# A change to a kernel

A Trainium2 kernel in Tile for eight cores. Each change is traced through the code before it is run; then its result is given, and at the end why.

## The inputs

From the reference program:

~~~python
kernel_name = 'mk_cond_seq_d2_seqx_r4_610567'
~~~

The reference program's inputs, by name, type and shape, before any split over the cores:

~~~text
x: bfloat16 [8, 256, 288]
cond_1152: bfloat16 [8, 288]
L0_cond_qkv_w: bfloat16 [288, 864]
L0_cond_qkv_b: bfloat16 [864]
L0_cond_proj_w: bfloat16 [288, 288]
L0_cond_proj_b: bfloat16 [288]
L0_cond_fc1_w: bfloat16 [288, 1152]
L0_cond_fc1_b: bfloat16 [1152]
L0_cond_fc2_w: bfloat16 [1152, 288]
L0_cond_fc2_b: bfloat16 [288]
L0_cond_ada_w: bfloat16 [288, 1728]
L0_cond_ada_b: bfloat16 [1728]
L1_cond_g1: bfloat16 [1]
L1_cond_g2: bfloat16 [1]
L1_cond_qkv_w: bfloat16 [864, 288]
L1_cond_qkv_b: bfloat16 [864]
L1_cond_qg: bfloat16 [1]
L1_cond_kg: bfloat16 [1]
L1_cond_proj_w: bfloat16 [288, 288]
L1_cond_proj_b: bfloat16 [288]
L1_cond_fc1_w: bfloat16 [1152, 288]
L1_cond_fc1_b: bfloat16 [1152]
L1_cond_fc2_w: bfloat16 [288, 1152]
L1_cond_fc2_b: bfloat16 [288]
L1_cond_ada_w: bfloat16 [1728, 288]
L1_cond_ada_b: bfloat16 [1728]
~~~

## The kernel

This version passes the check below.

~~~python
import math
import concourse.tile as tile
import concourse.bass as bass
from concourse import mybir
from concourse.masks import make_identity
dt = mybir.dt
A = mybir.ActivationFunctionType
O = mybir.AluOpType
X = mybir.AxisListType.X
BF = dt.bfloat16
F32 = dt.float32
D = 288
H = 16
DH = 18
GROUPS = [list(range(8))]
def input_shard_spec():
    b = ("core_a", "core_b", "hbm")
    return {
        "x": (b, None, None),
        "L1_cond_qkv_w": (b, None),
        "L1_cond_proj_w": (b, None),
        "L1_cond_ada_w": (b, None),
        "L1_cond_ada_b": (b,),
    }
def view(base, *dims):
    return bass.AP(tensor=base.tensor, offset=base.offset, ap=[list(base.ap[0])] + [list(d) for d in dims])
def kernel(tc, ins, outs):
    nc = tc.nc
    V, S, T, G = nc.vector, nc.scalar, nc.tensor, nc.gpsimd
    def tables(name):
        return tc.issue_after(tc.keep_in_program_order(S.preload_act_table_set(name)).ins)
    KC = (96, 96, 97)
    with tc.sbuf_pool(name="cst", bufs=1) as cst, \
         tc.sbuf_pool(name="wts", bufs=1) as wts, \
         tc.sbuf_pool(name="act", bufs=1) as act, \
         tc.sbuf_pool(name="tmp", bufs=3) as tmp, \
         tc.tile_pool(name="drm", bufs=1, space=bass.MemoryType.DRAM) as drm, \
         tc.psum_pool(name="pb", bufs=2) as pb, \
         tc.psum_pool(name="pm", bufs=2) as pm, \
         tc.psum_pool(name="pv", bufs=2) as pv:
        xbf = act.tile([128, 2, D], BF, name="xbf")
        xv = ins["x"][0].rearrange("(m b f u) d -> b m f (u d)", m=8, b=2, f=8)
        for b in range(2):
            nc.sync.dma_start(out=xbf[64 * b:64 * b + 64].rearrange("p u d -> p (u d)"), in_=xv[b])
        call = cst.tile([8, D], BF, name="call")
        nc.sync.dma_start(out=call[:], in_=ins["cond_1152"][:, :])
        dpid = V.partition_id()
        def rows96(t, src, lo=0, hi=None, eng=nc.sync):
            eng.dma_start(out=t[0:96, :, lo:hi], in_=src.rearrange("(c p) d -> p c d", p=96)[:, :, lo:hi])
        def row(dst, src, eng=nc.sync):
            eng.dma_start(out=dst, in_=src[:].unsqueeze(0))
        wqkv0 = wts.tile([97, 3, 3 * D + 16], BF, name="wqkv0")
        G.memset(wqkv0[:, :, 3 * D:], 0.0)
        rows96(wqkv0, ins["L0_cond_qkv_w"], 0, 3 * D, nc.scalar)
        ada0 = wts.tile([97, 3, 6 * D], BF, name="ada0")
        rows96(ada0, ins["L0_cond_ada_w"], 0, 2 * D)
        row(wqkv0[96:97, 2, 0:3 * D], ins["L0_cond_qkv_b"], nc.scalar)
        row(ada0[96:97, 2, :], ins["L0_cond_ada_b"])
        sq_ = wts.tile([108, D], BF, name="sq_")
        nc.sync.dma_start(out=sq_[:], in_=ins["L1_cond_qkv_w"][:, :])
        sp_ = wts.tile([36, D], BF, name="sp_")
        nc.sync.dma_start(out=sp_[:], in_=ins["L1_cond_proj_w"][:, :])
        sa_ = wts.tile([108, 2, D], BF, name="sa_")
        nc.sync.dma_start(out=sa_[:], in_=ins["L1_cond_ada_w"].rearrange("(c p) d -> p c d", p=108))
        pid = nc.sync.partition_id()
        s1_ = wts.tile([128, 2, D], BF, name="s1_")
        nc.sync.dma_start(out=s1_[:, 0, :], in_=ins["L1_cond_fc1_w"][bass.ds(pid * 128, 128), :])
        nc.sync.dma_start(out=s1_[:, 1, :], in_=ins["L1_cond_fc1_w"][1024:1152, :])
        s2_ = wts.tile([96, 3, 2, 128], BF, name="s2_")
        f2v = ins["L1_cond_fc2_w"].rearrange("(c p) d -> p c d", p=96)
        nc.sync.dma_start(out=s2_[:, :, 0, :], in_=f2v[:, :, bass.ds(pid * 128, 128)])
        nc.sync.dma_start(out=s2_[:, :, 1, :], in_=f2v[:, :, 1024:1152])
        aT1 = wts.tile([97, 3, 216], BF, name="aT1")
        row(aT1[96:97, 2, :], ins["L1_cond_ada_b"])
        wp0 = wts.tile([72, 4, D], BF, name="wp0")
        wpv = ins["L0_cond_proj_w"].rearrange("(g f u d) n -> u g f d n", g=2, f=4, u=2)
        for c in range(4):
            nc.sync.dma_start(out=wp0[:, c, :], in_=wpv[c // 2, c % 2])
        bp0 = wts.tile([1, D], BF, name="bp0")
        row(bp0[:], ins["L0_cond_proj_b"])
        rows96(ada0, ins["L0_cond_ada_w"], 2 * D, 6 * D)
        w10 = wts.tile([97, 3, 4 * D], BF, name="w10")
        rows96(w10, ins["L0_cond_fc1_w"], 0, 4 * D)
        row(w10[96:97, 2, :], ins["L0_cond_fc1_b"])
        w20 = wts.tile([128, 9, D], BF, name="w20")
        nc.sync.dma_start(out=w20[:], in_=ins["L0_cond_fc2_w"].rearrange("(c p) d -> p c d", p=128))
        b20 = wts.tile([1, D], BF, name="b20")
        row(b20[:], ins["L0_cond_fc2_b"])
        NR = 272
        wA = wts.tile([97, 8, 3, NR], BF, name="wA")
        for lo, n, nm in ((0, 108, "qkv"), (108, 128, "fc1"), (236, 36, "proj")):
            nc.sync.dma_start(out=wA[96:97, :, 2, lo:lo + n],
                              in_=ins["L1_cond_%s_b" % nm][0:8 * n].rearrange("(o r n) -> o r n", o=1, r=8))
        w18 = wts.tile([97, 3, 128], BF, name="w18")
        row(w18[96:97, 2, :], ins["L1_cond_fc1_b"][1024:1152])
        w2A = wts.tile([128, 8, D], BF, name="w2A")
        w28 = wts.tile([128, D], BF, name="w28")
        b21 = wts.tile([1, D], BF, name="b21")
        row(b21[:], ins["L1_cond_fc2_b"])
        gv = cst.tile([128, 4], BF, name="gv")
        for i, n in enumerate(("g1", "g2", "qg", "kg")):
            nc.sync.dma_start(out=gv[:, i:i + 1], in_=ins["L1_cond_" + n][:].unsqueeze(0).to_broadcast([128, 1]))
        S.preload_act_table_set("natural_log_exp_and_others")
        ident = cst.tile([128, 128], BF, name="ident")
        make_identity(nc, ident[:])
        epst = cst.tile([128, 1], F32, name="epst")
        V.memset(epst[:], 1e-6)
        ln256 = cst.tile([128, 1], F32, name="ln256")
        V.memset(ln256[:], 0.5 * math.log(65536.0))
        ones = cst.tile([96, 128], BF, name="ones")
        V.memset(ones[:], 1.0)
        ones128 = cst.tile([128, 1], BF, name="ones128")
        V.memset(ones128[:], 1.0)
        sel = cst.tile([128, 4, 16], BF, name="sel")
        V.memset(sel[:], 0.0)
        for j in range(4):
            V.memset(view(sel[32 * j:32 * j + DH, 0, j:j + 1], [20, 4]), 1.0)
        selT = cst.tile([16, 4, 128], BF, name="selT")
        oh = cst.tile([128, H, 8], BF, name="oh")
        nb = cst.tile([128, 128], BF, name="nb")
        for j in range(4):
            r = slice(32 * j, 32 * j + 32)
            G.tensor_copy(oh[r], ident[r, 32 * j:32 * j + 8].unsqueeze(1).to_broadcast([32, H, 8]))
        G.tensor_scalar(nb[:], oh[:].rearrange("p a m -> p (a m)"), -1.0, 1e30, O.add, O.mult)
        perm = cst.tile([128, 4, 128], BF, name="perm")
        for j in range(4):
            for r in range(4):
                s = j ^ r
                G.tensor_copy(view(perm[:, j, 64 * (s & 1) + 8 * (s >> 1):][:, 0:1], [16, 4], [1, 8]),
                              view(ident[:, 8 * r:8 * r + 1], [32, 4], [1, 8]))
        pt = pm.tile([96, 3, 8], BF, name="pm")
        for c in range(3):
            T.transpose(pt[:, c, :], call[:, 96 * c:96 * c + 96], ident[0:8, 0:8])
        e = cst.tile([96, 3, 8], F32, name="e")
        S.activation(e[:], pt[:], A.Exp, scale=-1.0)
        V.tensor_scalar(e[:], e[:], 1.0, None, O.add)
        V.reciprocal(e[:], e[:])
        scA = cst.tile([97, 3, 8], BF, name="scA")
        V.memset(scA[96:97], 1.0)
        V.tensor_tensor(scA[0:96], pt[:], e[:], O.mult)
        sc = cst.tile([97, 3], BF, name="sc")
        V.tensor_copy(sc[:].unsqueeze(2), scA[:, :, bass.ds(dpid, 1)])
        def ada_cols(w, mts, out):
            p = pm.tile([96, 18], F32, name="pm")
            for mt in mts:
                for c in range(3):
                    T.matmul(p[:, mt:mt + 1], lhsT=w[0:KC[c], c, mt * 96:(mt + 1) * 96], rhs=sc[0:KC[c], c:c + 1],
                             start=(c == 0), stop=(c == 2))
            V.tensor_copy(out[:, mts[0]:mts[-1] + 1], p[:, mts[0]:mts[-1] + 1])
        xr = act.tile([128, 2, D], F32, name="xr")
        V.tensor_copy(xr[:], xbf[:])
        def normed_T(layer, onep, shift):
            xn = tmp.tile([128, 2, D], BF, name="xn")
            hT = tmp.tile([97, 3, 256], BF, name="hT")
            V.memset(hT[96:97, 2, :], 1.0)
            pt = pm.tile([96, 3, 256], BF, name="pm")
            for t in range(2):
                st = tmp.tile([128, 6], F32, name="st")
                mv = tmp.tile([128, 2], F32, name="mv")
                rs = tmp.tile([128, 1], F32, name="rs")
                if layer == 0:
                    V.bn_stats(st[:], xr[:, t, :])
                    V.bn_aggr(mv[:], st[:])
                    S.activation(rs[:], mv[:, 1:2], A.Ln, bias=epst[:])
                    S.activation(rs[:], rs[:], A.Exp, scale=-0.5)
                    V.tensor_scalar(xn[:, t, :], xr[:, t, :], mv[:, 0:1], rs[:], O.subtract, O.mult)
                else:
                    sq = tmp.tile([128, D], F32, name="sq")
                    S.activation(sq[:], xr[:, t, :], A.Square, accum_out=rs[:])
                    V.tensor_scalar(rs[:], rs[:], 1e-24, None, O.max)
                    S.activation(rs[:], rs[:], A.Ln, scale=65536.0)
                    S.activation(rs[:], rs[:], A.Exp, scale=-0.5, bias=ln256[:])
                    V.tensor_scalar(xn[:, t, :], xr[:, t, :], rs[:], None, O.mult)
                for c in range(3):
                    T.transpose(pt[:, c, t * 128:(t + 1) * 128], xn[:, t, c * 96:(c + 1) * 96], ident[:])
            for c in range(3):
                if c == 1:
                    S.activation(hT[0:96, c, :], pt[:, c, :], A.Identity, scale=onep[:, c:c + 1], bias=shift[:, c:c + 1])
                else:
                    V.tensor_scalar(hT[0:96, c, :], pt[:, c, :], onep[:, c:c + 1], shift[:, c:c + 1], O.mult, O.add)
            return hT
        lall = cst.tile([128, 4, 16], F32, name="lall")
        def attn0(hT, wp, bp, safe=False):
            qkv = act.tile([128, 3, 4, 4, 64], BF, name="qkv0")
            n = 0
            for s in (1, 0, 2):
                p = pb.tile([128, 4, 4, 64], F32, name="pb")
                for a in range(4):
                    for c in range(3):
                        for jj in range(4):
                            o = s * D + (4 * a + jj) * DH
                            rhs = view(hT[0:KC[c], c, 64 * jj:64 * jj + 1], [-128 if jj & 2 else 128, 2],
                                       [-64 if jj & 1 else 64, 2], [1, 64])
                            T.matmul(p[32 * jj:32 * jj + 32, a], lhsT=wqkv0[0:KC[c], c, o:o + 32], rhs=rhs,
                                     start=(c == 0), stop=(c == 2))
                for r in range(4):
                    w = {0: 128, 2: 64}.get(r, 32)
                    for q in range(0, 128, w):
                        q2 = 32 * ((q // 32) ^ r)
                        o, i = qkv[q:q + w, s, :, r, :], p[q2:q2 + w, :, r, :]
                        if n % 2:
                            S.copy(o, i)
                        else:
                            V.tensor_copy(o, i)
                        n += 1
            def grp(s, rows, f):
                return view(qkv[rows, s, 0, 0, f:f + 1], [8, 128])
            if safe:
                mx = tmp.tile([128, 32], BF, name="mx")
                for f in range(8):
                    for j in range(4):
                        p = pb.tile([128, 128], F32, name="pb")
                        r = slice(32 * j, 32 * j + 8)
                        T.matmul(p[:], lhsT=oh[r].rearrange("p a m -> p (a m)"), rhs=nb[r], start=True, stop=False)
                        r = slice(32 * j, 32 * j + DH)
                        T.matmul(p[:], lhsT=grp(0, r, f), rhs=grp(1, r, f), start=False, stop=True)
                        V.tensor_reduce(mx[:, 4 * f + j:4 * f + j + 1], p[:], axis=X, op=O.max)
                pt = pm.tile([32, 128], BF, name="pm")
                T.transpose(pt[:], mx[:], ident[:])
                nmx = tmp.tile([32, 128], BF, name="nmx")
                V.tensor_scalar(nmx[:], pt[:], -1.0, None, O.mult)
            o = [pv.tile([128, 16, DH + 1], F32, name="pv") for _ in range(2)]
            pes = {}
            for ih in range(2):
                sp = [pb.tile([128, 2, 4, 128], F32, name="pb") for _ in range(2)]
                for j in range(4):
                    r = slice(32 * j, 32 * j + 8)
                    T.matmul(sp[j // 2][:, j % 2], lhsT=oh[r].rearrange("p a m -> p (a m)"),
                             rhs=nb[r].unsqueeze(1).to_broadcast([8, 4, 128]), start=True, stop=False)
                for i in range(4):
                    for j in range(4):
                        r = slice(32 * j, 32 * j + DH)
                        T.matmul(sp[j // 2][:, j % 2, i, :], lhsT=grp(1, r, 4 * ih + i), rhs=grp(0, r, 4 * ih + i),
                                 start=False, stop=(i == 3 and not safe))
                if safe:
                    for i in range(4):
                        for j in range(4):
                            g = 16 * ih + 4 * i + j
                            T.matmul(sp[j // 2][:, j % 2, i, :], lhsT=ident[0:32, g:g + 1].to_broadcast([32, 128]), rhs=nmx[:],
                                     start=False, stop=(i == 3))
                for q in range(2):
                    pe = tmp.tile([128, 8, 128], BF, name="pe", bufs=4)
                    S.activation(pe[:], sp[q][:].rearrange("p a i c -> p (a i) c"), A.Exp, scale=DH ** -0.5)
                    pes[ih, q] = pe
            ve = act.tile([128, 8, 4, DH + 1], BF, name="ve")
            V.memset(ve[:, :, :, DH:DH + 1], 1.0)
            pt = pm.tile([128, 8, 4, 32], BF, name="pm")
            for i in range(8):
                T.transpose(pt[:, i].rearrange("p j d -> p (j d)"), grp(2, slice(0, 128), i), ident[:])
            V.tensor_copy(ve[:, :, :, 0:DH], pt[:, :, :, 0:DH])
            for ih in range(2):
                for q in range(2):
                    for jl in range(2):
                        for i in range(4):
                            T.matmul(o[q][:, jl * 8 + ih * 4 + i, :], lhsT=pes[ih, q][:, jl * 4 + i, :],
                                     rhs=ve[:, 4 * ih + i, 2 * q + jl, :], start=True, stop=True)
            at = tmp.tile([128, 2, 2, 8, DH], BF, name="at")
            for u in range(2):
                rc = tmp.tile([128, 2, 8, 1], F32, name="rc")
                ou = o[u][:].rearrange("p (b f) d -> p b f d", b=2)
                lu = lall[:, u].rearrange("p (b f o) -> p b f o", b=2, o=1)
                V.tensor_copy(lu, ou[:, :, :, DH:DH + 1])
                V.reciprocal(rc[:], lu)
                V.tensor_tensor(at[:, :, u], ou[:, :, :, 0:DH], rc[:].to_broadcast([128, 2, 8, DH]), O.mult)
            aT = tmp.tile([72, 4, 256], BF, name="aT0")
            pt = pm.tile([72, 4, 256], BF, name="pm")
            for b in range(2):
                for c in range(4):
                    T.transpose(pt[:, c, 128 * b:128 * b + 128],
                                at[:, b, c // 2, 4 * (c % 2):4 * (c % 2) + 4, :].rearrange("p f d -> p (f d)"),
                                perm[:, 2 * (c // 2) + b, :])
                (V.tensor_copy if b else S.copy)(aT[:, :, 128 * b:128 * b + 128], pt[:, :, 128 * b:128 * b + 128])
            for t in range(2):
                p = pv.tile([128, D], F32, name="pv")
                for c in range(4):
                    T.matmul(p[:], lhsT=aT[:, c, t * 128:(t + 1) * 128], rhs=wp[:, c, :], start=(c == 0), stop=False)
                T.matmul(p[:], lhsT=ones[0:1, :], rhs=bp[:], start=False, stop=True)
                V.tensor_tensor(xr[:, t, :], xr[:, t, :], p[:], O.add)
        def attn1(hT, wp, safe=False):
            qk = act.tile([128, 4, 2, 256], BF, name="qk")
            sq = act.tile([128, 4, 2, 256], BF, name="sqk")
            v = act.tile([128, 2, H, DH + 1], BF, name="v1")
            V.memset(v[:, :, :, DH:DH + 1], 1.0)
            for hf in range(2):
                for g in (2 * hf, 2 * hf + 1):
                    p = pm.tile([128, 2, 256], F32, name="pm")
                    for s in range(2):
                        for c in range(3):
                            for j in range(4):
                                o = s * D + (4 * g + j) * DH
                                T.matmul(p[32 * j:32 * j + 32, s, :], lhsT=wA[0:KC[c], o // 108, c, o % 108:o % 108 + 32],
                                         rhs=hT[0:KC[c], c, :], start=(c == 0), stop=(c == 2))
                    S.copy(qk[:, g], p[:])
                    V.tensor_tensor(sq[:, g], qk[:, g], qk[:, g], O.mult)
                p = pm.tile([16, 256], F32, name="pm")
                for i in range(4):
                    T.matmul(p[:], lhsT=sel[:, i, :], rhs=sq[:, 2 * hf + i // 2, i % 2, :], start=(i == 0), stop=(i == 3))
                rn = tmp.tile([16, 256], F32, name="rn")
                rnb = tmp.tile([16, 256], BF, name="rnb")
                V.tensor_scalar(rn[:], p[:], 1e-24, None, O.max)
                S.activation(rn[:], rn[:], A.Ln, scale=65536.0)
                S.activation(rnb[:], rn[:], A.Exp, scale=-0.5, bias=ln256[0:16, :])
                for g in (2 * hf, 2 * hf + 1):
                    p = pm.tile([128, 2, 256], F32, name="pm")
                    for s in range(2):
                        T.matmul(p[:, s, :], lhsT=selT[:, 2 * (g % 2) + s, :], rhs=rnb[:], start=True, stop=True)
                    V.tensor_tensor(qk[:, g], qk[:, g], p[:], O.mult)
            for t in range(2):
                p = pv.tile([128, D], F32, name="pv")
                for o in (576, 648, 756):
                    n = 108 - o % 108
                    for c in range(3):
                        T.matmul(p[:, o - 576:o - 576 + n], lhsT=hT[0:KC[c], c, t * 128:(t + 1) * 128],
                                 rhs=wA[0:KC[c], o // 108, c, o % 108:108], start=(c == 0), stop=(c == 2))
                V.tensor_copy(v[:, t, :, 0:DH], p[:].rearrange("p (h d) -> p h d", h=H))
            if safe:
                mx = tmp.tile([128, 2, H], BF, name="mx")
                V.tensor_scalar(qk[:, :, 0, :], qk[:, :, 0, :], gs[:, 2:3], None, O.mult)
                for h in range(H):
                    r = slice(32 * (h % 4), 32 * (h % 4) + DH)
                    p = pb.tile([128, 2, 512], F32, name="pb")
                    for t in range(2):
                        T.matmul(p[:, t, 0:256], lhsT=qk[r, h // 4, 0, t * 128:(t + 1) * 128], rhs=qk[r, h // 4, 1, :],
                                 start=True, stop=True)
                        V.tensor_reduce(mx[:, t, h:h + 1], p[:, t, 0:256], axis=X, op=O.max)
                pt = pm.tile([16, 2, 128], BF, name="pm")
                for t in range(2):
                    T.transpose(pt[:, t], mx[:, t], ident[:])
                nmx = tmp.tile([16, 2, 128], BF, name="nmx1")
                V.tensor_scalar(nmx[:], pt[:], -1.0, None, O.mult)
            o = [pv.tile([128, H, DH + 1], F32, name="pv") for _ in range(2)]
            for hp in range(8):
                g, j0 = hp // 2, 2 * (hp % 2)
                sp = pb.tile([128, 2, 2, 256], F32, name="pb")
                for kt in range(2):
                    for j in range(2):
                        r = slice(32 * (j0 + j), 32 * (j0 + j) + DH)
                        T.matmul(sp[:, j, kt, :], lhsT=qk[r, g, 1, kt * 128:(kt + 1) * 128], rhs=qk[r, g, 0, :],
                                 start=True, stop=not safe)
                        if safe:
                            h = 2 * hp + j
                            T.matmul(sp[:, j, kt, :], lhsT=ident[0:16, h:h + 1].to_broadcast([16, 128]),
                                     rhs=nmx[:].rearrange("p t q -> p (t q)"), start=False, stop=True)
                pe = tmp.tile([128, 2, 2, 256], BF, name="pe1")
                S.activation(pe[:], sp[:], A.Exp, scale=1.0 if safe else gs[:, 2:3])
                for j in range(2):
                    h = 2 * hp + j
                    for t in range(2):
                        for kt in range(2):
                            T.matmul(o[t][:, h, :], lhsT=pe[:, j, kt, t * 128:(t + 1) * 128], rhs=v[:, kt, h, :],
                                     start=(kt == 0), stop=(kt == 1))
            at = tmp.tile([128, 2, H, DH], BF, name="at")
            aT = tmp.tile([97, 3, 256], BF, name="aT")
            V.memset(aT[96:97, 2, :], 1.0)
            pt = pm.tile([96, 3, 256], BF, name="pm")
            for t in range(2):
                rc = tmp.tile([128, H, 1], F32, name="rc")
                lt = lall[:, 2 + t].unsqueeze(2)
                V.tensor_copy(lt, o[t][:, :, DH:DH + 1])
                V.reciprocal(rc[:], lt)
                V.tensor_tensor(at[:, t], o[t][:, :, 0:DH], rc[:].to_broadcast([128, H, DH]), O.mult)
                for c in range(3):
                    T.transpose(pt[:, c, t * 128:(t + 1) * 128],
                                at[:, t].rearrange("p h d -> p (h d)")[:, c * 96:(c + 1) * 96], ident[:])
                (V.tensor_copy if t else S.copy)(aT[0:96, :, 128 * t:128 * t + 128], pt[:, :, 128 * t:128 * t + 128])
            for t in range(2):
                p = pv.tile([128, D], F32, name="pv")
                for c in range(3):
                    T.matmul(p[:], lhsT=aT[0:KC[c], c, t * 128:(t + 1) * 128], rhs=wp[0:KC[c], :, c, :],
                             start=(c == 0), stop=(c == 2))
                V.tensor_tensor(xr[:, t, :], xr[:, t, :], p[:], O.add)
        def mlp(hT, w1, w2, b2, func, out):
            m = act.tile([128, 9, 256], BF, name="m")
            po = [pv.tile([128, D], F32, name="pv") for _ in range(2)]
            for q in range(3):
                n = 4 if q < 2 else 1
                p = pb.tile([128, 4, 256], F32, name="pb")
                for i in range(n):
                    for c in range(3):
                        T.matmul(p[:, i, :], lhsT=w1(4 * q + i, c), rhs=hT[0:KC[c], c, :], start=(c == 0), stop=(c == 2))
                S.activation(m[:, 4 * q:4 * q + n, :], p[:, 0:n, :], func)
            for t in range(2):
                for c in range(9):
                    T.matmul(po[t][:], lhsT=m[:, c, t * 128:(t + 1) * 128], rhs=w2(c), start=(c == 0), stop=False)
                T.matmul(po[t][:], lhsT=ones[0:1, :], rhs=b2[:], start=False, stop=True)
                V.tensor_tensor(out[:, t, :], xr[:, t, :], po[t][:], O.add)
        acol0 = act.tile([96, 18], F32, name="acol0")
        onep0 = act.tile([96, 6], F32, name="onep0")
        ada_cols(ada0, range(0, 6), acol0)
        V.tensor_scalar(onep0[:, 0:3], acol0[:, 3:6], 1.0, None, O.add)
        hT = normed_T(0, onep0[:, 0:3], acol0[:, 0:3])
        g0 = [act.tile([128, D], BF, name="g0_%d" % i) for i in range(2)]
        wp0g = wts.tile([72, 4, D], BF, name="wp0g")
        bp0g = wts.tile([1, D], BF, name="bp0g")
        w20g = wts.tile([128, 9, D], BF, name="w20g")
        b20g = wts.tile([1, D], BF, name="b20g")
        def fold0():
            ada_cols(ada0, range(9, 15), acol0)
            V.tensor_scalar(onep0[:, 3:6], acol0[:, 12:15], 1.0, None, O.add)
            for i, mt in enumerate((6, 15)):
                p = pm.tile([128, D], F32, name="pm")
                for c in range(3):
                    T.matmul(p[:], lhsT=sc[0:KC[c], c:c + 1].to_broadcast([KC[c], 128]),
                             rhs=ada0[0:KC[c], c, mt * 96:mt * 96 + D], start=(c == 0), stop=(c == 2))
                V.tensor_copy(g0[i][:], p[:])
            G.tensor_tensor(wp0g[:], wp0[:], g0[0][0:72].unsqueeze(1).to_broadcast([72, 4, D]), O.mult)
            G.tensor_tensor(bp0g[:], bp0[:], g0[0][0:1], O.mult)
            G.tensor_tensor(w20g[:], w20[:], g0[1][:].unsqueeze(1).to_broadcast([128, 9, D]), O.mult)
            G.tensor_tensor(b20g[:], b20[:], g0[1][0:1], O.mult)
        myA = wts.tile([96, 3, NR], BF, name="myA")
        my2 = wts.tile([128, D], BF, name="my2")
        a1d = drm.tile([8, 216], F32, name="a1d")
        acol1 = act.tile([96, 18], F32, name="acol1")
        onep1 = act.tile([96, 6], F32, name="onep1")
        gs = cst.tile([128, 3], F32, name="gs")
        def share1():
            G.tensor_scalar(gs[:, 0:2], gv[:, 0:2], math.sqrt(D), None, O.mult)
            G.tensor_tensor(gs[:, 2:3], gv[:, 2:3], gv[:, 3:4], O.mult)
            G.tensor_scalar(gs[:, 2:3], gs[:, 2:3], math.sqrt(DH), None, O.mult)
            for i in range(4):
                pt = pm.tile([16, 128], BF, name="pm")
                T.transpose(pt[:], sel[:, i, :], ident[:])
                S.copy(selT[:, i, :], pt[:])
            for c in range(3):
                pt = pm.tile([96, 2, 108], BF, name="pm")
                for i in range(2):
                    T.transpose(pt[:, i, :], sa_[:, i, 96 * c:96 * c + 96], ident[0:108, 0:108])
                S.copy(aT1[0:96, c, :], pt[:].rearrange("p i n -> p (i n)"))
            p = pm.tile([8, 216], F32, name="pm")
            for c in range(3):
                T.matmul(p[:], lhsT=scA[0:KC[c], c, :], rhs=aT1[0:KC[c], c, :], start=(c == 0), stop=(c == 2))
            a1 = act.tile([8, 216], F32, name="a1")
            S.copy(a1[:], p[:])
            for c in range(3):
                pt = pm.tile([96, NR], BF, name="pm")
                cs = slice(96 * c, 96 * c + 96)
                T.transpose(pt[:, 0:108], sq_[:, cs], ident[0:108, 0:108])
                T.transpose(pt[:, 108:236], s1_[:, 0, cs], ident[:])
                T.transpose(pt[:, 236:272], sp_[:, cs], ident[0:36, 0:36])
                S.copy(myA[:, c, :], pt[:])
            pt = pm.tile([128, 2, D], BF, name="pm")
            for i in range(2):
                for c in range(3):
                    T.transpose(pt[:, i, 96 * c:96 * c + 96], s2_[:, c, i, :], ident[0:96, 0:96])
            S.copy(my2[:], pt[:, 0, :])
            S.copy(w28[:], pt[:, 1, :])
            pt = pm.tile([96, 3, 128], BF, name="pm")
            for c in range(3):
                T.transpose(pt[:, c, :], s1_[:, 1, 96 * c:96 * c + 96], ident[:])
            S.copy(w18[0:96], pt[:])
            with tc.collective(replica_groups=GROUPS, shared_outs=[wA[0:96], w2A[:], a1d[:]], sems=1) as cc:
                (recv,) = cc.sems
                n = cc.remote_dma_broadcast_einops(a1d[:], a1[:], remote_sem=recv, rearrange="R S f -> S R f")
                n += cc.remote_dma_broadcast_einops(wA[0:96].rearrange("p r c n -> p r (c n)"), myA[:].rearrange("p c n -> p (c n)"),
                                                    remote_sem=recv, repeat="R p f -> S p R f")
                n += cc.remote_dma_broadcast_einops(w2A[:], my2[:], remote_sem=recv, repeat="R p f -> S p R f")
                cc.wait_inc(recv, n, acquire=[wA[0:96], w2A[:], a1d[:]])
        wp1g = wts.tile([97, 8, 3, 36], BF, name="wp1g")
        w21g = wts.tile([128, 9, D], BF, name="w21g")
        b21g = wts.tile([1, D], BF, name="b21g")
        g1t = [act.tile([128, D], BF, name="g1_%d" % i) for i in range(2)]
        def fold1():
            nc.sync.dma_start(out=acol1[:], in_=a1d[:].rearrange("r f -> (r f)").rearrange("(v p) -> p v", p=96))
            for i in range(2):
                V.tensor_scalar(onep1[:, 3 * i:3 * i + 3], acol1[:, 9 * i + 3:9 * i + 6], 1.0, None, O.add)
                V.tensor_scalar(onep1[:, 3 * i:3 * i + 3], onep1[:, 3 * i:3 * i + 3], gs[0:96, i:i + 1], None, O.mult)
            th = act.tile([96, 2, 3], F32, name="th")
            S.activation(th[:], acol1[:].rearrange("p (i v) -> p i v", i=2)[:, :, 6:9], A.Exp, scale=2.0)
            V.tensor_scalar(th[:], th[:], 1.0, None, O.add)
            V.reciprocal(th[:], th[:])
            V.tensor_scalar(th[:], th[:], -2.0, 1.0, O.mult, O.add)
            for i in range(2):
                dg = tmp.tile([96, 3, 96], BF, name="dg")
                for c in range(3):
                    V.tensor_scalar(dg[:, c, :], ident[0:96, 0:96], th[:, i, c:c + 1], None, O.mult)
                p = pm.tile([128, D], F32, name="pm")
                T.matmul(p[:], lhsT=ones[:], rhs=dg[:].rearrange("p c n -> p (c n)"), start=True, stop=True)
                V.tensor_copy(g1t[i][:], p[:])
            gr = g1t[0][:].rearrange("p (r n) -> p r n", r=8)
            G.tensor_tensor(wp1g[0:96], wA[0:96, :, :, 236:272], gr[0:96].unsqueeze(2).to_broadcast([96, 8, 3, 36]), O.mult)
            G.tensor_tensor(wp1g[96:97, :, 2], wA[96:97, :, 2, 236:272], gr[96:97], O.mult)
            G.tensor_tensor(w21g[:, 0:8], w2A[:], g1t[1][:].unsqueeze(1).to_broadcast([128, 8, D]), O.mult)
            G.tensor_tensor(w21g[:, 8], w28[:], g1t[1][:], O.mult)
            G.tensor_tensor(b21g[:], b21[:], g1t[1][0:1], O.mult)
        xo = act.tile([128, 2, D], BF, name="xo")
        def mlp0(hT):
            mlp(hT, lambda i, c: w10[0:KC[c], c, 128 * i:128 * i + 128], lambda c: w20g[:, c, :], b20g, A.Gelu, xr)
        def mlp1(hT):
            mlp(hT, lambda i, c: (wA[0:KC[c], i, c, 108:236] if i < 8 else w18[0:KC[c], c, :]),
                lambda c: w21g[:, c, :], b21g, A.Gelu_apprx_tanh, xo)
        fold0()
        attn0(hT, wp0g, bp0g)
        share1()
        hT = normed_T(0, onep0[:, 3:6], acol0[:, 9:12])
        with tables("gelu_and_others"):
            mlp0(hT)
        with tables("natural_log_exp_and_others"):
            fold1()
            hT = normed_T(1, onep1[:, 0:3], acol1[:, 0:3])
            attn1(hT, wp1g)
            hT = normed_T(1, onep1[:, 3:6], acol1[:, 9:12])
        okl = act.tile([128, 64], F32, name="okl")
        okn = act.tile([128, 1], F32, name="okn")
        oki = act.tile([1, 1], dt.int32, name="oki")
        lf = lall[:].rearrange("p t h -> p (t h)")
        V.tensor_scalar(okl[:], lf, 1e-30, None, O.is_ge)
        V.scalar_tensor_tensor(okl[:], lf, 1e36, okl[:], O.is_le, O.mult)
        V.tensor_reduce(okn[:], okl[:], axis=X, op=O.add)
        okb = act.tile([128, 1], BF, name="okb")
        V.tensor_copy(okb[:], okn[:])
        p = pm.tile([1, 1], F32, name="pm")
        T.matmul(p[:], lhsT=okb[:], rhs=ones128[:], start=True, stop=True)
        V.tensor_copy(oki[:], p[:])
        with tables("gelu_apprx_tanh_and_others"):
            mlp1(hT)
        okv = nc.values_load(oki[:])
        with tc.If(okv < 128 * 64):
            V.tensor_copy(xr[:], xbf[:])
            hT = normed_T(0, onep0[:, 0:3], acol0[:, 0:3])
            attn0(hT, wp0g, bp0g, True)
            mlp0(normed_T(0, onep0[:, 3:6], acol0[:, 9:12]))
            attn1(normed_T(1, onep1[:, 0:3], acol1[:, 0:3]), wp1g, True)
            mlp1(normed_T(1, onep1[:, 3:6], acol1[:, 9:12]))
        every = act.tile([128, 8, 2 * D], BF, name="every")
        with tc.collective(replica_groups=GROUPS, shared_outs=[every[:]], sems=1) as cc:
            (recv,) = cc.sems
            cc.remote_dma_broadcast_einops(every[:], xo[:].rearrange("p t d -> p (t d)"), remote_sem=recv, repeat="R p f -> S p R f")
            cc.wait_inc(recv, 16, acquire=[every[:]])
        ov = outs[0].rearrange("r (m b f u) d -> b m f r (u d)", m=8, b=2, f=8)
        for b in range(2):
            for m in range(8):
                nc.sync.dma_start(out=ov[b, m], in_=every[64 * b + 8 * m:64 * b + 8 * m + 8])
~~~

## The check

Each version is built for the chip and then run in the instruction-level simulator with its race detector on. The run must end, and the outputs must be finite and agree with the reference within bounds. A version can fail by a data race, a semaphore race, a deadlock, NaN or inf, wrong values, a read of memory that it has not written, or a refusal by the build. The simulator fills memory that was never written with NaN and refuses most reads of bytes that still belong to an earlier tile. Tile gives a tile its slot at its first write; tiles of one tag take their slots in the order in which the code first writes them, while other ready work may be reordered; a deadlock over slots is found when the kernel is built. The race detector takes semaphore waits and drains, with what follows from them, as order. Queue order serves between TensorE's matmuls and transposes, except in the row-tile case below; on another engine it does not order a compute instruction's write after an earlier compute instruction's read, whatever the distance. It also counts as data races, when nothing orders them, two engines on one PSUM bank and 32-partition quadrant, reads included; two matmuls from different row tiles of one tiling mode into one bank and quadrant; and two Pool instructions in which different Q7 cores both read or both write the same 16 partitions, the cores being counted from each operand's start partition. A wait on an engine's compute instruction covers its earlier compute instructions. Most reads of SBUF or PSUM bytes last written under another tensor's name are refused, padding included.

## Change 1, to the kernel above

~~~diff
--- before.py
+++ after.py
@@ -514,7 +514,7 @@
         with tables("gelu_apprx_tanh_and_others"):
             mlp1(hT)
         okv = nc.values_load(oki[:])
-        with tc.If(okv < 128 * 64):
+        with tc.If(okv <= 128 * 64):
             V.tensor_copy(xr[:], xbf[:])
             hT = normed_T(0, onep0[:, 0:3], acol0[:, 0:3])
             attn0(hT, wp0g, bp0g, True)
~~~

### Trace

1. The diff has one hunk. It alters `with tc.If(okv < 128 * 64):` to `with tc.If(okv <= 128 * 64):`. No buffer, tag, shape, semaphore or index is edited. What changes is when the body runs, and so whether `attn0(..., True)` and `attn1(..., True)` run.

2. What value does `okv` take? `okl` is [128, 64] and each entry is 0 or 1: `O.is_ge` against 1e-30, then `O.is_le` against 1e36 times the first result. `okn` sums 64 entries per partition, at most 64, which is exact in BF. The matmul with `ones128` sums 128 partitions, at most 8192 = 128 * 64. With ordinary inputs every softmax sum lies in range, so `okv` = 8192. Before, 8192 < 8192 was false and the body was skipped. Now 8192 <= 8192 is true, and no reachable value makes it false. The recovery path always runs.

3. Does the body read anything unwritten? `xr` is rewritten from `xbf`, which persists in a bufs=1 pool. `onep0`, `acol0`, `onep1`, `acol1`, `wp0g`, `wp1g`, `w20g`, `w21g` and `gs` were all written in the main path under the same names. `mx` in `attn0` is written at columns 4f+j for f 0..7 and j 0..3, all 32, before the transpose. `nmx` is written whole. This closes.

4. Are the values right? For ih=1, i=2, j=3, g = 16+8+3 = 27, and f = 6 gives 4*6+3 = 27, so the subtracted row matches. Subtracting a per-query maximum leaves the softmax unchanged, and the sum column uses the same `pe`. In `attn1`, `qk[:, :, 0, :]` is premultiplied by `gs[:, 2:3]` and the Exp uses scale 1.0. The mathematics closes.

5. The maximum loop in `attn0`: `p` is a new `pb` tile per (f, j). Both of its matmuls use rows starting at 32*j (K=8, then K=18), hence one row tile. The next holder of the slot must wait for `V.tensor_reduce` to have read it, which follows both matmuls. This closes at that read.

6. The score tiles in `attn0`: `sp` is [128, 2, 4, 128] F32, and each `[:, j % 2]` is 4*128*4 = 2048 bytes, one bank. So each j owns one bank. The mask matmul with `oh[r]` and the four score matmuls with `grp(1, r, ...)` all start at partition 32*j. For j=1 they are in row tile 32, for j=3 in row tile 96. Without `safe`, a bank sees only one row tile.

7. The safe matmuls: `lhsT=ident[0:32, g:g + 1].to_broadcast([32, 128]), rhs=nmx[:]`, written to `sp[j // 2][:, j % 2, i, :]`. K is 32 and the start partition is 0, so the row tile is 0 for every j. Question: does that share a bank with another row tile? For ih=0, i=0, j=1 the write lands in the bank of j=1, all four quadrants, which row tile 32 has just written with i=0..3. The i=3, j=1 score matmul is only four TensorE instructions earlier in the code. For j=2 and j=3 the partners are row tiles 64 and 96. Operands of 18 and 32 rows both fit 32-row tiles, and both drive 128 columns: one tiling mode.

8. Does anything order them? The safe matmul waits for `nmx`, a VectorE product whose own input came from earlier TensorE work, the `mx` transpose. That wait says nothing of score matmuls written later in the code. No other engine touches `sp` between the two groups; the Exp reads it only afterwards. The Trainium skill's PSUM page says that different row tiles cannot access one bank at the same time and that software must synchronise them. Queue order does not serve across row tiles of one tiling mode in one bank and quadrant, and Tile gives two TensorE instructions that write one tile only queue order. The suspicion stands: an unordered pair on one bank and quadrant.

9. `attn1` repeats it. `sp` is [128, 2, 2, 256] F32, a bank per j. The score matmul uses rows 32*(j0+j), and the added one uses `ident[0:16, ...]`, row tile 0. At hp=0, j=1, row tile 32 writes and row tile 0 accumulates straight after, on the same columns. Its maximum loop keeps one row tile per `p`, with one bank per t, and closes.

10. Weighing: the build keeps the same instruction structure apart from a comparison, and values and initialised reads close. The fault certain once the branch is taken is the row-tile conflict in `attn0`, met first at the `nmx` matmuls for j=1, with `attn1` later. The forecast is a data race in PSUM.

Verdict before the run: it fails with a data race (chance of passing: 14 in 100).

### Result

The version failed with a data race.

~~~text
concourse.bass_interp.WorkerRaceCondition: Worker process crashed during simulation: 1 (exit code 1), 2 (exit code 1), 3 (exit code 1), 4 (exit code 1), 5 (exit code 1), 6 (exit code 1), 7 (exit code 1), 8 (exit code 1)
Worker 1 raised bass_rust.PsumBankConflict: PSUM bank conflict (core 0): PE WRITE(pb_1652) and the earlier PE WRITE(pb_1652) both use PSUM bank 3, partitions 0-31, and nothing orders them: the earlier instruction is PE instruction #1820 and engine PE is only synchronized with PE instructions through #1788. PSUM collision: two Tensor Engine matmuls from different row tiles (stationary operands at SBUF partitions 32 and 0, tiling mode 32x128) write the same PSUM bank quadrant (partitions 0-127 and 0-127) without ordering. The PE array runs different row tiles of one tiling mode concurrently; on  [cut]
Prior Instruction I-1671 :  PE Matmult out=[dt.float32@pb_1652_set+896:[[1024, 128], [1, 128]]] in=[dt.bfloat16@qkv0_1336_set+98307:[[3072, 18], [8, 128]], dt.bfloat16@qkv0_1336_set+99331:[[3072, 18], [8, 128]]] start_tensor_calc=False stop_tensor_calc=False tile_size=(32, 128) tile_position=(32, 0) ldweights=False  layer=timed_kernel
Current Instruction I-1675 :  PE Matmult out=[dt.float32@pb_1652_set+512:[[1024, 128], [1, 128]]] in=[dt.bfloat16@nmx_1648_set:[[128, 32], [1, 128]], dt.bfloat16@ident_178_set+1:[[128, 32], [0, 128]]] start_tensor_calc=False stop_tensor_calc=False tile_size=(32, 128) tile_position=(0, 0) ldweights=False  layer=timed_kernel
Prior Instruction Traceback:
File "kernel.py", line 520, in kernel
attn0(hT, wp0g, bp0g, True)
File "kernel.py", line 233, in attn0
T.matmul(sp[j // 2][:, j % 2, i, :], lhsT=grp(1, r, 4 * ih + i), rhs=grp(0, r, 4 * ih + i),
~~~

## Trying a fix

Steps 7 and 8 found this fault. The message's `pb_1652`, bank 3, is the bank of j=1: prior I-1671 (PE #1820) is the i=3 score matmul at `tile_position=(32, 0)`, current I-1675 is the i=0 `nmx` matmul at (0, 0), and PE is synchronised only through #1788. Each `nmx` matmul needs its scores' row tile; step 9's `attn1` pair too.

~~~diff
--- before.py
+++ after.py
@@ -216,7 +216,9 @@
                         T.matmul(p[:], lhsT=grp(0, r, f), rhs=grp(1, r, f), start=False, stop=True)
                         V.tensor_reduce(mx[:, 4 * f + j:4 * f + j + 1], p[:], axis=X, op=O.max)
-                pt = pm.tile([32, 128], BF, name="pm")
-                T.transpose(pt[:], mx[:], ident[:])
-                nmx = tmp.tile([32, 128], BF, name="nmx")
+                mxr = tmp.tile([128, 4, 32], BF, name="mxr")
+                V.tensor_copy(mxr[:], mx[:].unsqueeze(1).to_broadcast([128, 4, 32]))
+                pt = pm.tile([128, 128], BF, name="pm")
+                T.transpose(pt[:], mxr[:].rearrange("p a g -> p (a g)"), ident[:])
+                nmx = tmp.tile([128, 128], BF, name="nmx")
                 V.tensor_scalar(nmx[:], pt[:], -1.0, None, O.mult)
             o = [pv.tile([128, 16, DH + 1], F32, name="pv") for _ in range(2)]
@@ -237,5 +239,7 @@
                         for j in range(4):
                             g = 16 * ih + 4 * i + j
-                            T.matmul(sp[j // 2][:, j % 2, i, :], lhsT=ident[0:32, g:g + 1].to_broadcast([32, 128]), rhs=nmx[:],
+                            r = slice(32 * j, 32 * j + 32)
+                            g += 32 * j
+                            T.matmul(sp[j // 2][:, j % 2, i, :], lhsT=ident[r, g:g + 1].to_broadcast([32, 128]), rhs=nmx[r],
                                      start=False, stop=(i == 3))
                 for q in range(2):
@@ -324,8 +328,10 @@
                                  start=True, stop=True)
                         V.tensor_reduce(mx[:, t, h:h + 1], p[:, t, 0:256], axis=X, op=O.max)
-                pt = pm.tile([16, 2, 128], BF, name="pm")
+                mxr = tmp.tile([128, 2, 8, H], BF, name="mxr1")
+                V.tensor_copy(mxr[:], mx[:].unsqueeze(2).to_broadcast([128, 2, 8, H]))
+                pt = pm.tile([128, 2, 128], BF, name="pm")
                 for t in range(2):
-                    T.transpose(pt[:, t], mx[:, t], ident[:])
-                nmx = tmp.tile([16, 2, 128], BF, name="nmx1")
+                    T.transpose(pt[:, t], mxr[:, t].rearrange("p a h -> p (a h)"), ident[:])
+                nmx = tmp.tile([128, 2, 128], BF, name="nmx1")
                 V.tensor_scalar(nmx[:], pt[:], -1.0, None, O.mult)
             o = [pv.tile([128, H, DH + 1], F32, name="pv") for _ in range(2)]
@@ -339,7 +345,8 @@
                                  start=True, stop=not safe)
                         if safe:
-                            h = 2 * hp + j
-                            T.matmul(sp[:, j, kt, :], lhsT=ident[0:16, h:h + 1].to_broadcast([16, 128]),
-                                     rhs=nmx[:].rearrange("p t q -> p (t q)"), start=False, stop=True)
+                            r = slice(32 * (j0 + j), 32 * (j0 + j) + 16)
+                            h = 32 * (j0 + j) + 2 * hp + j
+                            T.matmul(sp[:, j, kt, :], lhsT=ident[r, h:h + 1].to_broadcast([16, 128]),
+                                     rhs=nmx[r].rearrange("p t q -> p (t q)"), start=False, stop=True)
                 pe = tmp.tile([128, 2, 2, 256], BF, name="pe1")
                 S.activation(pe[:], sp[:], A.Exp, scale=1.0 if safe else gs[:, 2:3])
~~~

Four copies of the 32 maxima, or eight of the 16, fill all 128 transposed partitions, so each `nmx` matmul starts at its scores' own partition and picks the same row through `ident`. Every bank then sees one row tile and queue order serves. The added tiles are under 1 KiB per buffer per partition, and `pt` stays within a bank. The risk left is a second fault in the recovery body; values are probably within bounds. Chance of passing: 77 in 100.

The patched version passed the check.

The pass confirms that the row-tile conflict is gone with the recovery path still taken, and that its values agree. The patch cures the fault by placement: it adds no wait between the matmuls and takes back no part of the change. It costs two copies and wider tiles. The `attn1` hunks ran only together with the `attn0` ones, so their need is not proven by a run, and the patched version was not run on a chip.

## Why change 1 failed

The rule is from the Trainium skill's PSUM page: different row tiles of one tiling mode must not write one bank and quadrant at the same time, and software has to order them. Before the change, `okv < 128 * 64` was false with every softmax sum in range, and that skip alone protected these lines.

A chip could raise the same collision: the same page reports error 1004 at four or more fp32 columns per matmul; here there are 128.

The trace in hindsight. The forecast before the first run was right. Steps 7 and 8 decided it and hold. The result settles that the branch is taken, as step 2 computed, and that the `nmx` dependency gives no order to the later score matmuls, as step 8 argued.

Step 9's second conflict, in `attn1`, was never reached by the failing run. The patched version mends it together with the first, so no run shows it alone. That version keeps the `<=`, so its pass supports step 4's account of the recovery path's values, with the same maxima now copied to each row tile.

To carry over. When a condition change makes a dormant branch run, check its matmuls as new code: matmuls of one tiling mode that write one PSUM bank and quadrant, helper matmuls with `ident` included, should have operands starting in the same row tile, or be ordered by a wait or an explicit drain.
